# A change to a kernel

A Trainium2 kernel in raw Bass. Each change is traced through the code before it is run; then its result is given, and at the end why.

## The inputs

The reference program's inputs, by name, type and shape:

~~~text
x: float32 [6250, 48]
src: int32 [206250]
dst: int32 [206250]
edge_attr_40: float32 [206250, 40]
edge_weight: float32 [206250]
node_type_119: int32 [6250]
node_vec: float32 [6250]
L0_gnn_W1: float32 [48, 40]
L0_gnn_b1: float32 [48]
L0_gnn_W2: float32 [48, 48]
L0_gnn_b2: float32 [48]
L0_gnn_emb: float32 [119, 32]
L0_gnn_adaptW: float32 [32, 32]
L0_gnn_gamma: float32 [48]
L0_gnn_beta: float32 [48]
~~~

## The kernel

This version passes the check below. Parts that the changes do not touch are left out, as marked.

~~~python
import math
from contextlib import ExitStack
import concourse.bass as bass
from concourse import mybir
N, H, R, NEL, GE = 6250, 48, 40, 119, 32
E = 206250
P = 128
NB = -(-N // P)
T = 8
G = -(-E // (P * T))
EP = G * P * T
C = G * T
TBL = H + 1 + NEL
MW = H + 1
PW = 3 * MW
REC = (PW + 1) // 2 + 1
NA, NBL = 7, 8
J = 16
ZB = 7
ZL = 4
# ... lines 21 to 31 stand in the diff
def build(nc, x, src, src_rows, dst_rows, weight, ea, z_nodes, z_row, mult_nodes,
          w1t, b1, w2t, b2, embt, adaptwt, gamma, beta, table, node_rows, sorted_rec, out):
    f32, bf16 = mybir.dt.float32, mybir.dt.bfloat16
    i32, u32 = mybir.dt.int32, mybir.dt.uint32
    ALU, ACT, AX = mybir.AluOpType, mybir.ActivationFunctionType, mybir.AxisListType
    ctx = ExitStack()
    with ctx:
        def sb(name, shape, dt):
            return ctx.enter_context(nc.sbuf_tensor(name, shape, dt))
        def sem(name):
            return ctx.enter_context(nc.semaphore(name))
        bank4 = ctx.enter_context(nc.psum_tensor("banks0_3", [P, 4 * 512], f32))
        bank = [bank4[:, 512 * i:512 * (i + 1)] for i in range(4)] +\
            [ctx.enter_context(nc.psum_tensor(f"bank{i}", [P, 512], f32)) for i in range(4, 8)]
        src_i = sb("src_i", [P, C], i32)
        hi_i = sb("hi_i", [P, C], i32)
# ... lines 48 to 54 stand in the diff
        tb = big1[:, :].bitcast(bf16).rearrange("p (b k c) -> p b k c", k=3, c=TBL)
        iota_f = sb("iota_f", [P, P], f32)
        iota_p = sb("iota_p", [P, 1], f32)
        ident_f = sb("ident_f", [P, P], f32)
        before_b = sb("before_b", [P, P], bf16)
        ones_b = sb("ones_b", [P, P], bf16)
        ones_f = sb("ones_f", [P, P], f32)
        row_i = sb("row_i", [P, 1], i32)
        row_a = sb("row_a", [P, 2], i32)
# ... lines 64 to 70 stand in the diff
        embt_s = sb("embt_s", [GE, NEL], f32)
        adwt_s = sb("adwt_s", [GE, GE], f32)
        pt_s = sb("pt_s", [GE, NEL], f32)
        at_s = sb("at_s", [NEL, NEL], f32)
        z_i = sb("z_i", [P, NB], i32)
# ... lines 76 to 78 left out
        low_g = sb("low_g", [GP, GB], f32)
        high_g = sb("high_g", [GP, GB], f32)
        fits = sb("fits", [GP, GB], f32)
        low_dg = sb("low_dg", [GP, GB, GP], f32)
        fit_all = sb("fit_all", [P, 2], f32)
# ... lines 84 to 93 stand in the diff
        tmp_f = sb("tmp_f", [P, NB], f32)
        ends = sb("ends", [P, NB], f32)
        shift = sb("shift", [P, NB + 1], f32)
        item_no = sb("item_no", [P, IB], f32)
# ... lines 98 to 107 stand in the diff
        pos_t = [sb(f"pos_t{u}", [P, T], u32) for u in range(2)]
        eat_s = sb("eat_s", [2 * R, 512], f32)
# ... lines 110 to 123 left out
        rec3_all = sb("rec3_all", [P, S3 * K3 * REC], f32)
        rec3 = [rec3_all[:, u * K3 * REC:(u + 1) * K3 * REC].rearrange("p (t c) -> p t c", c=REC)
                for u in range(S3)]
        oh3_all = sb("oh3_all", [P, 2 * K3 * P], f32)
        oh3 = [oh3_all[:, u * K3 * P:(u + 1) * K3 * P].bitcast(bf16)[:, 0:K3 * P]
# ... lines 129 to 134 left out
        oh_a = big1[:, 0:C * NA // 2].bitcast(bf16).rearrange("p (g a j) -> p g a j", a=NA, j=J)
        oh_b = big2[:, 0:C * NBL // 2].bitcast(bf16).rearrange("p (b c) -> p b c", b=NBL)
# ... lines 137 to 142 left out
               .rearrange("p (k e) -> p k e", k=2) for u in range(2)]
        dst_g, src_g = (big1[0:GP, 8192 + o:8192 + o + GB * P * T].bitcast(i32)
# ... lines 145 to 150 stand in the diff
        xn = big1[:, SW:SW + NB * H].rearrange("p (b c) -> p b c", c=H)
        y1 = big1[:, SW + NB * H:SW + 2 * NB * H].rearrange("p (b c) -> p b c", c=H)
        rec_b = [a[:, :, :].bitcast(bf16)[:, :, 0:PW].rearrange("p t (k c) -> p t k c", k=3) for a in rec_t]
        xb = work[:, 0:NB * H].rearrange("p (b c) -> p b c", c=H)
# ... lines 155 to 161 stand in the diff
            z_ready zs_ready base_moved eat_psum eat_ready
# ... lines 163 to 169 stand in the diff
        win_in = [sem(f"win_in{u}") for u in range(2)]
# ... lines 171 to 176 stand in the diff
            return ap.unsqueeze(ap.ndim).to_broadcast(list(ap.shape) + [n])
        def over_mid(ap, n):
            return ap.unsqueeze(1).to_broadcast([ap.shape[0], n] + list(ap.shape[1:]))
# ... lines 180 to 194 stand in the diff
            sp.dma_start(src_i[:, :], src).then_inc(s["src_in"], 16)
            sp.dma_start(dst_g, dst_rows.rearrange("(g b p) t -> g b (p t)", b=GB, p=P).bitcast(i32))\
# ... lines 197 to 205 left out
            sp.wait_ge(s["rows_b_ready"], GB)
            sp.dma_start(node_rows.rearrange("(g b) e -> g (b e)", b=GB),
                         rows_b[:, :, :, :].rearrange("g b k e -> g (b k e)")).then_inc(s["row_table_out"], 16)
            def attributes(i, u, first):
                g = 2 * i + u
                if not first:
                    sp.wait_ge(s["eat_psum"], g - 1)
                sp.dma_start(ea_t[u][:, :], ea[bass.ds(g * P, P), :]).then_inc(ea_in[u], 16)
                if not first:
                    sp.wait_ge(s["oht_ready"], g - 1)
                sp.dma_start(row_t[u], node_rows[bass.ds(g, 1), :].rearrange("a e -> (a e)")
                             .partition_broadcast(P)).then_inc(row_in[u], 16)
# ... lines 218 to 229 left out
            def window(i, u, first, low):
                g = 2 * i + u
                if low is not None:
                    if not first:
                        sp.wait_ge(s["win_psum"], g - 1)
                    sp.dma_start(win_t[u][:, 0, :], table[bass.ds(low, P), :]).then_inc(win_in[u], 16)
                else:
                    if not first:
                        sp.wait_ge(rows_in[u], P * i)
                    sp.dma_start(dst_t[u][:, :], dst_rows[bass.ds(g * P, P), :]).then_inc(idx_in[u], 16)
# ... lines 240 to 271 stand in the diff
            full = N // P
            end = HALVES[0][1]
            sp.dma_start(out[0:end * P, :].rearrange("(b p) c -> p b c", p=P),
                         y2[:, 0:end, :]).then_inc(s["out_done"], 16)
            sp.wait_ge(s["y_ready"], 2)
            sp.dma_start(out[end * P:full * P, :].rearrange("(b p) c -> p b c", p=P),
                         y2[:, end:full, :]).then_inc(s["out_done"], 16)
            sp.dma_start(out[full * P:N, :], y2[0:N - full * P, full, :]).then_inc(s["out_done"], 16)
            sp.wait_ge(s["out_done"], 48)
        @block.gpsimd
        def _(pool):
            step = [0]
            def link(ins):
                step[0] += 1
                ins.then_inc(s["pool_step"], 1)
                pool.wait_ge(s["pool_step"], step[0])
            def iota(t, pattern, cm):
                link(pool.iota(t, pattern, base=0, channel_multiplier=cm, allow_small_or_imprecise_dtypes=True))
            iota(iota_f[:, :], [[1, P]], 0)
            iota(iota_p[:, :], [[0, 1]], 1)
# ... lines 292 to 298 stand in the diff
                link(pool.memset(rec_t[u][:, :, :], 0.0))
            link(pool.memset(hid_s[2 * H:2 * H + 1, :], 1.0))
            link(pool.memset(half_pi[:, :], math.pi / 2))
            link(pool.memset(ident_f[:, :], 0.0))
            link(pool.memset(before_b[:, :], 1.0))
            link(pool.affine_select(out=ident_f[:, :], in_=ident_f[:, :], compare_op=ALU.not_equal, fill=1.0,
                                    base=0, pattern=[[-1, P]], channel_multiplier=1))
            link(pool.affine_select(out=before_b[:, :], in_=before_b[:, :], compare_op=ALU.is_gt, fill=0.0,
                                    base=0, pattern=[[1, P]], channel_multiplier=-1))
            pool.memset(w1bd[:, :], 0.0).then_inc(s["consts_ready"], 1)
            pool.memset(w2bd[:, :], 0.0).then_inc(s["consts_ready"], 1)
            def gather(i, u):
                pool.wait_ge(idx_in[u], 16 * i + 16)
                pool.sem_inc(s["pool_turn"], 1)
# ... lines 313 to 316 left out
            def scatter(i, u):
# ... lines 318 to 321 left out
                pool.sem_inc(s["pool_turn"], 1)
                for t in range(T):
                    pool.indirect_dma_start(sorted_rec, bass.IndirectOffsetOnAxis(ap=pos_t[u][:, t:t + 1], axis=0),
# ... lines 325 to 330 stand in the diff
                    scatter(i, 0)
                    scatter(i, 1)
            with pool.Else():
                gather(0, 0)
                gather(0, 1)
                with pool.Fori(0, HALF - 1) as i:
                    scatter(i, 0)
                    gather(i + 1, 0)
                    scatter(i, 1)
# ... lines 340 to 350 stand in the diff
                pool.wait_ge(s["part_ready"], j + 1)
                if not first or u:
                    pool.wait_ge(s["part_added"], j)
                pool.sem_inc(s["pool_turn"], 1)
                dest = big1[:, bass.ds(b * PW, PW)]
                pool.tensor_tensor(dest, dest, part3[u % 2][:, :], ALU.add).then_inc(s["part_added"], 1)
# ... lines 357 to 362 left out
        def _(act):
            act.wait_ge(s["consts_ready"], 2)
# ... lines 365 to 374 left out
            act.activation(pt_s[:, :], bank[1][0:GE, 0:NEL], ACT.Copy).then_inc(s["pt_ready"], 1)
            act.wait_ge(s["at_psum"], 1)
            act.activation(at_s[:, :], bank[1][0:NEL, 128:128 + NEL], ACT.Copy).then_inc(s["at_ready"], 1)
# ... lines 378 to 380 left out
            def adapt_rows(i):
                for k in range(ZB):
                    act.wait_ge(s["rows_psum"], ZB * i + k + 1)
                    act.activation(tb[:, bass.ds(i * ZB + k, 1), :, MW:TBL].rearrange("p b k c -> p (b k) c"),
                                   bank[1 + k][:, 0:3 * NEL].rearrange("p (k c) -> p k c", k=3),
                                   ACT.Copy).then_inc(s["rows_ready"], 1)
            act.wait_ge(s["x_in"], 16)
            def split(h, k):
# ... lines 389 to 395 stand in the diff
            adapt_rows(3)
            act.wait_ge(s["rows_b_ready"], GB)
            for k in range(3):
                split(1, k)
                adapt_rows(ZL + k)
            def group(i, u, first):
                g = 2 * i + u
                prev = not first or u > 0
                act.wait_ge(s["eat_psum"], g + 1)
                if prev:
                    act.wait_ge(s["hid_psum"], g)
                act.activation(eat_s[:, :], mlp_bank[0:2 * R, :], ACT.Copy).then_inc(s["eat_ready"], 1)
                act.wait_ge(s["hid_psum"], g + 1)
                if prev:
                    act.wait_ge(s["gate_psum"], g)
                act.activation(hid_s[0:2 * H, :], mlp_bank[0:2 * H, :], ACT.Silu,
                               bias=b1c[:, :]).then_inc(s["hid_ready"], 1)
            def parts(i, u, first):
                g = 2 * i + u
                if not first:
                    act.wait_ge(rec_out[u], P * i)
# ... lines 417 to 430 left out
            with act.Fori(2, HALF) as i:
                group(i, 0, False)
                parts(i - 1, 1, False)
                group(i, 1, False)
                parts(i, 0, False)
            parts(HALF - 1, 1, False)
            def item(i, u, first, more):
# ... lines 438 to 444 stand in the diff
                act.activation(part3[v][:, :], bank[v][:, 0:PW], ACT.Copy).then_inc(s["part_ready"], 1)
                if v and more:
                    load_chunk(act, u, c)
            for u in range(S3):
# ... lines 449 to 454 left out
            for n in range(2):
                for h, (first_b, end) in enumerate(HALVES):
                    act.wait_ge(s["centred_ready"], 2 * n + h + 1)
                    act.activation(sq[:, first_b:end], y1[:, first_b:end], ACT.Square).then_inc(s["sq_ready"], 1)
                act.wait_ge(s["var_ready"], n + 1)
                act.activation(stat[1][:, :], stat[0][:, :], ACT.Sqrt).then_inc(s["std_ready"], 1)
        @block.vector
        def _(dve):
            step = [0]
            def link(ins):
                step[0] += 1
                ins.then_inc(s["dve_step"], 1)
                dve.wait_ge(s["dve_step"], step[0])
# ... lines 468 to 473 left out
            for a in range(NA):
                nc.vector.tensor_scalar(oh_a[:, :, a, :], dig_a.rearrange("p (g j) -> p g j", j=J), float(a), None,
                                        ALU.is_equal)\
                    .then_inc(s["hist_in"], 1)
            for b in range(NBL):
                nc.vector.tensor_scalar(oh_b[:, b, :], dig_b, float(b), None, ALU.is_equal)\
                    .then_inc(s["hist_in"], 1)
            dve.wait_ge(s["hist_in"], NA + NBL)
# ... lines 482 to 485 left out
            dve.wait_ge(s["consts_ready"], 2)
# ... lines 487 to 493 left out
            link(nc.vector.tensor_reduce(low_g[:, :], dst_g, AX.X, ALU.min))
            link(nc.vector.tensor_reduce(high_g[:, :], dst_g, AX.X, ALU.max))
            link(nc.vector.tensor_scalar(low_g[:, :], low_g[:, :], float((NB - 1) * P), None, ALU.min))
            link(nc.vector.tensor_tensor(high_g[:, :], high_g[:, :], low_g[:, :], ALU.subtract))
# ... lines 498 to 508 stand in the diff
            def left_x(h, k):
                dve.wait_ge(s["split_ready"], 3 * h + k + 1)
                first_b, end = HALVES[h]
                nc.vector.tensor_tensor(xm[:, first_b:end, :], xm[:, first_b:end, :], tb[:, first_b:end, k, 0:MW], ALU.subtract)\
# ... lines 513 to 519 left out
            link(nc.vector.tensor_tensor(at_r[:, :], at_s[:, :], at3[:, 0, :], ALU.subtract))
            link(nc.vector.tensor_copy(at3[:, 1, :], at_r[:, :]))
            link(nc.vector.tensor_tensor(at_r[:, :], at_r[:, :], at3[:, 1, :], ALU.subtract))
# ... lines 523 to 533 stand in the diff
            nc.vector.tensor_copy(low_i[:, :], bank[0][0:1, 64:64 + G]).then_inc(s["windows_ready"], 1)
            nc.vector.tensor_copy(windowed[:, :], fit_all[0:1, 1:2]).then_inc(s["windows_ready"], 1)
            left_x(0, 1)
            types(3)
            dve.wait_ge(s["srcg_in"], 16)
            link(nc.vector.tensor_scalar(src_g, src_g, P - 1, None, ALU.bitwise_and))
# ... lines 540 to 548 stand in the diff
            types(ZL + 2)
            nc.vector.tensor_scalar(z_b[:, :], z_i[:, :], float(-ZBIAS), float(1 << ZSHIFT), ALU.add, ALU.mult)\
                .then_inc(s["zb_ready"], 1)
            dve.wait_ge(s["cos_ready"], 1)
            link(nc.vector.tensor_scalar(cutw[:, :], cutw[:, :], 1.0, 0.5, ALU.add, ALU.mult))
# ... lines 554 to 587 stand in the diff
                    dve.wait_ge(s["place_psum"], g - 1)
                nc.vector.tensor_tensor(oh_hi[u][:, :, :], over_last(hi_i[:, bass.ds(g * T, T)], NB),
                                        over_mid(iota_f[:, 0:NB], T), ALU.is_equal).then_inc(s["hi_ready"], 1)
                dve.wait_ge(row_in[u], 16 * i + 16)
                if again:
# ... lines 593 to 605 stand in the diff
                dve.wait_ge(s["place_i_ready"], g + 1)
                if again:
                    dve.wait_ge(rec_out[u], P * i)
                nc.vector.tensor_scalar(pos_t[u][:, :].bitcast(i32), place_i[:, :], (1 << ZSHIFT) - 1, None,
# ... lines 610 to 623 left out
            def message(g, i, u):
# ... lines 625 to 639 left out
                nc.vector.tensor_tensor(two(wh_s[:, :, :]), win_bank[:, :, :, 0:H],
                                        two(over_last(wm[:, :], H)), ALU.mult).then_inc(s["wh_ready"], 1)
# ... lines 642 to 645 left out
            def left(g, u):
                dve.wait_ge(s["part0_ready"], g + 1)
                dve.wait_ge(s["msg_ready"], g + 1)
                nc.vector.tensor_tensor(msg_r[:, :, :], msg_s[:, :, :], rec_b[u][:, :, 0, :], ALU.subtract)\
                    .then_inc(s["left_ready"], 1)
            def last_part(g, u):
                dve.wait_ge(s["part1_ready"], g + 1)
# ... lines 653 to 667 stand in the diff
            places(0, 0)
# ... lines 669 to 682 stand in the diff
            link(nc.vector.tensor_tensor(xb, xn, over_mid(bet[:, :], NB), ALU.add))
            def item(i, u, first):
                j = S3 * i + u
                v = u % 2
                dve.wait_ge(rec3_in[u], 16 * i + 16)
# ... lines 688 to 694 stand in the diff
            with dve.Fori(1, ITEMS // S3) as i:
                for u in range(S3):
                    item(i, u, False)
            dve.wait_ge(s["part_added"], ITEMS)
# ... lines 699 to 705 left out
            def norm(y, n):
                link(nc.vector.reduce_sum(stat[0][:, :], y, axis=AX.X))
                link(nc.vector.tensor_scalar(stat[0][:, :], stat[0][:, :], 1.0 / H, None, ALU.mult))
                for first_b, end in HALVES:
                    nc.vector.tensor_tensor(y[:, first_b:end], y[:, first_b:end], over_last(stat[0][:, first_b:end], H),
                                            ALU.subtract).then_inc(s["centred_ready"], 1)
                for h, (first_b, end) in enumerate(HALVES):
                    dve.wait_ge(s["centred_ready"], 2 * n + 2)
                    dve.wait_ge(s["sq_ready"], 2 * n + h + 1)
                    link(nc.vector.reduce_sum(stat[0][:, first_b:end], sq[:, first_b:end], axis=AX.X))
                nc.vector.tensor_scalar(stat[0][:, :], stat[0][:, :], 1.0 / H, EPS, ALU.mult, ALU.add)\
                    .then_inc(s["var_ready"], 1)
                dve.wait_ge(s["std_ready"], n + 1)
# ... lines 719 to 724 left out
            for first_b, end in HALVES:
                nc.vector.tensor_tensor(y2[:, first_b:end], y1[:, first_b:end], over_last(stat[0][:, first_b:end], H), ALU.mult)\
                    .then_inc(s["y_ready"], 1)
# ... lines 728 to 754 stand in the diff
            pe.wait_ge(s["at3_ready"], 1)
            def types(i, first):
# ... lines 757 to 764 left out
            with pe.Fori(1, NB // ZB) as i:
# ... lines 766 to 778 stand in the diff
                pe.wait_ge(ea_in[u], 16 * i + 16)
                if prev:
                    pe.wait_ge(s["hid_ready"], g)
                for k in range(T // 2):
                    last = nc.tensor.transpose(mlp_bank[0:2 * R, k * P:(k + 1) * P],
                                               ea_t[u][:, 2 * R * k:2 * R * (k + 1)], ident_f[:, :])
                last.then_inc(s["eat_psum"], 1)
                pe.wait_ge(s["hi_ready"], g + 1)
                if prev:
                    pe.wait_ge(s["base_moved"], g)
# ... lines 789 to 800 left out
                for t in range(T):
                    last = nc.tensor.matmul(count_bank, ones_b[:, :], oh_hi[u][:, t, :],
                                            start=t == 0, stop=t == T - 1)
                last.then_inc(s["place_psum"], 1)
# ... lines 805 to 813 left out
                for t in range(T):
                    for k in range(3):
                        last = nc.tensor.matmul(win_bank[:, t // 2, t % 2, :], oht[u][:, 1, t::T],
                                                win_t[u][:, 0 if windowed else t, k * TBL:(k + 1) * TBL],
                                                start=k == 0, stop=k == 2)
                last.then_inc(s["win_psum"], 1)
# ... lines 820 to 822 left out
                for k in range(T // 2):
                    last = nc.tensor.matmul(gate_psum[:, 2 * H * k:2 * H * (k + 1)], hid_s[:, k * P:(k + 1) * P],
                                            w2bd[:, :], start=True, stop=True)
                last.then_inc(s["gate_psum"], 1)
# ... lines 827 to 840 stand in the diff
                pe.wait_ge(s["oh3_ready"], j + 1)
                if not first or u >= 2:
                    pe.wait_ge(s["part_ready"], j - 1)
                for t in range(K3):
                    last = nc.tensor.matmul(bank[v][:, 0:PW], oh3[v][:, t, :],
                                            rec3[u][:, t, :].bitcast(bf16)[:, 0:PW],
                                            start=t == 0, stop=t == K3 - 1)
                last.then_inc(s["part_psum"], 1)
# ... lines 849 to 898 left out
~~~

## The check

Each version is built for the chip and then run in the instruction-level simulator with its race detector on. The run must end, and the outputs must be finite and agree with the reference within bounds. A version can fail by a data race, a semaphore race, a deadlock, NaN or inf, wrong values, a read of memory that it has not written, or a refusal by the build. The simulator fills memory that was never written with NaN and refuses most reads of bytes that still belong to an earlier tile.

## Change 1, to the kernel above

~~~diff
--- before.py
+++ after.py
@@ -21,11 +21,17 @@
 K3 = 8
 CH = EP // (P * K3)
 CSHIFT = (P * K3).bit_length() - 1
+PA = 37
+GA = 2 * PA
+STARTS = (0, GA, G)
+EARLY = G - GA - 2
+assert K3 == T and EARLY >= GA + NB
 IB = 4
-IP = -(-(CH + NB) // IB)
+IP = -(-(G - GA + NB) // IB)
 GB, GP = 2, G // 2
 ZSHIFT, ZBIAS = 18, 64
 ITEMS = IB * IP
+assert EARLY <= ITEMS
 S3 = 6
 CUTOFF = 6.0
 EPS = 1e-5
@@ -48,7 +54,6 @@
         src_f = sb("src_f", [P, C], f32)
         dist = sb("dist", [P, C], f32)
         rows_b = sb("rows_b", [GP, GB, 2, P * T], bf16)
-        own_row = sb("own_row", [GP, P * T], f32)
         cutw = sb("cutw", [P, C], f32)
         big1 = sb("big1", [P, NB * 3 * TBL // 2], f32)
         big2 = sb("big2", [P, 6464], f32)
@@ -64,7 +69,7 @@
         row_af = sb("row_af", [P, 2], f32)
         under_f = sb("under_f", [P, NBL, NB + 1], f32)
         same_j = sb("same_j", [P, J], f32)
-        diag = sb("diag", [NA * J, NBL, J], f32)
+        diag = sb("diag", [NA * J, 2, NBL, J], f32)
         w1bd = sb("w1bd", [2 * R, 2 * H], f32)
         w2bd = sb("w2bd", [2 * H + 1, 2 * H], f32)
         b1c = sb("b1c", [2 * H, 1], f32)
@@ -84,10 +89,11 @@
         low_i = sb("low_i", [1, G], i32)
         windowed = sb("windowed", [1, 1], i32)
         mult_s = sb("mult_s", [P, NB], f32)
-        digits = sb("digits", [NA * J, NBL], f32)
-        base = sb("base", [P, NB + 1], f32)
+        digits = sb("digits", [NA * J, 2, NBL], f32)
+        starts = sb("starts", [P, 2, NB + 1], f32)
+        base = sb("base", [P, NB], f32)
         half_pi = sb("half_pi", [P, 1], f32)
-        base_i = sb("base_i", [P, NB + 1], i32)
+        starts_i = sb("starts_i", [P, 2, NB + 1], i32)
         first_c = sb("first_c", [P, NB], f32)
         last_c = sb("last_c", [P, NB], f32)
         tmp_i = sb("tmp_i", [P, NB], i32)
@@ -98,10 +104,10 @@
         past = sb("past", [P, IB, NB], f32)
         past_d = sb("past_d", [P, IB, NB], f32)
         item_v = sb("item_v", [P, 2, IB], f32)
-        item_dg = sb("item_dg", [IP, 2, IB, IP], f32)
-        item_low = sb("item_low", [P, ITEMS], f32)
-        item_bkt = sb("item_bkt", [1, ITEMS], i32)
-        item_chk = sb("item_chk", [1, ITEMS], i32)
+        item_dg = sb("item_dg", [IP, 2, 2, IB, IP], f32)
+        item_low = sb("item_low", [P, 2 * ITEMS], f32)
+        item_bkt = sb("item_bkt", [1, 2 * ITEMS], i32)
+        item_chk = sb("item_chk", [1, 2 * ITEMS], i32)
         ea_t = [sb(f"ea_t{u}", [P, T * R], f32) for u in range(2)]
         dst_t = [sb(f"dst_t{u}", [P, T], u32) for u in range(2)]
         rec_t = [sb(f"rec_t{u}", [P, T, REC], f32) for u in range(2)]
@@ -145,6 +151,7 @@
                         .rearrange("p (b e) -> p b e", b=GB) for o in (0, GB * P * T))
         row_t = [a[:, 0:P * T].bitcast(bf16) for a in (src_i, dist)]
         zoh = big2[0:NEL, 0:NB * P // 2].bitcast(bf16)
+        own_row = rec3_all[0:GP, 2560:2560 + P * T]
         xm = rec3_all[:, 0:NB * MW].rearrange("p (b c) -> p b c", c=MW)
         SW = (NB + 1) * PW
         sums = big1[:, 0:SW].rearrange("p (b k c) -> p b k c", k=3, c=MW)
@@ -155,7 +162,7 @@
         y2 = big2[:, 0:NB * H].rearrange("p (b c) -> p b c", c=H)
         sq = big2[:, 2560:2560 + NB * H].rearrange("p (b c) -> p b c", c=H)
         names = """src_in dist_in consts_in z_in zrow_in x_in dstg_in srcg_in table_out row_table_out rows_b_ready
-            pool_turn pool_step consts_ready dve_step hist_in hist_ready digits_ready base_psum base_read
+            pool_turn dve_turn pool_step consts_ready dve_step hist_in hist_ready digits_ready base_psum base_read
             pt_psum pt_ready at_psum at_ready at3_ready zoh_ready rows_psum rows_ready split_ready left_x_ready
             zb_ready dist_clip cos_ready cutw_ready hilo_ready low_ready low_psum windows_ready
             hi_ready oht_ready place_psum place_picked place_f_ready place_i_ready pos_ready
@@ -163,7 +170,7 @@
             hid_psum hid_ready gate_psum gate_ready win_psum adapt_ready wm_ready wh_ready
             msg_ready part0_ready left_ready part1_ready rec_ready side_ready items_diag item_psum items_ready
             oh3_ready part_psum part_ready part_added sums_zero xn_in gb_in
-            centred_ready sq_ready var_ready std_ready y_ready out_done""".split()
+            early_oh_ready early_psum early_added centred_ready sq_ready var_ready std_ready y_ready out_done""".split()
         s = {n: sem(n) for n in names}
         ea_in = [sem(f"ea_in{u}") for u in range(2)]
         idx_in = [sem(f"idx_in{u}") for u in range(2)]
@@ -171,6 +178,7 @@
         row_in = [sem(f"row_in{u}") for u in range(2)]
         rows_in = [sem(f"rows_in{u}") for u in range(2)]
         rec_out = [sem(f"rec_out{u}") for u in range(2)]
+        early_in = [sem(f"early_in{u}") for u in range(2)]
         rec3_in = [sem(f"rec3_in{u}") for u in range(S3)]
         block = ctx.enter_context(nc.Block())
         def over_last(ap, n):
@@ -180,15 +188,16 @@
         win_bank = bank4[:, :].rearrange("p (k c) -> p k c", k=T // 2)[:, :, 0:2 * TBL]\
             .rearrange("p k (t c) -> p k t c", t=2)
         mlp_bank, gate_psum, place_psum = bank[4], bank[5], bank[7]
+        hist = [bank[0][0:NA * J, J * NBL * h:J * NBL * (h + 1)] for h in range(2)]
         gate_bank = gate_psum[:, 0:T * H].rearrange("p (t c) -> p t c", c=H)
         place_bank = place_psum[:, 0:T * NB].rearrange("p (t c) -> p t c", c=NB)
         count_bank = place_psum[:, T * NB:(T + 1) * NB]
         HALF = G // 2
         def chunk_of(eng, j):
             return eng.value_load(item_chk[0:1, bass.ds(j, 1)], min_val=0, max_val=CH - 1)
-        def load_chunk(eng, u, c):
+        def load_chunk(eng, u, c, signal=None):
             eng.dma_start(rec3[u][:, :, :], sorted_rec[bass.ds(c * (P * K3), P * K3), :]
-                          .rearrange("(p t) c -> p t c", t=K3)).then_inc(rec3_in[u], 16)
+                          .rearrange("(p t) c -> p t c", t=K3)).then_inc(signal or rec3_in[u], 16)
         HALVES = ((0, ZL * ZB), (ZL * ZB, NB))
         @block.sync
         def _(sp):
@@ -240,32 +249,46 @@
             def lows(i):
                 return [sp.value_load(low_i[0:1, bass.ds(i + u * GP, 1)], min_val=0, max_val=(NB - 1) * P)
                         for u in range(2)]
+            sp.wait_ge(s["items_ready"], 2)
             sp.wait_ge(s["windows_ready"], 2)
             fast = sp.value_load(windowed[0:1, 0:1], min_val=0, max_val=1)
             sp.wait_ge(s["table_out"], 32)
+            def group(i, u, low, early, first_early=False):
+                attributes(i, u, False)
+                window(i, u, False, low)
+                if early:
+                    m = 2 * i + u - (GA + 2)
+                    c = chunk_of(sp, m)
+                    if first_early:
+                        for v in range(2):
+                            sp.wait_ge(rec_out[v], 16 * T * PA)
+                    else:
+                        sp.wait_ge(s["early_psum"], m - 1)
+                    load_chunk(sp, u, c, early_in[u])
+            def groups(low_of):
+                for u, low in enumerate(low_of(0)):
+                    window(0, u, True, low)
+                with sp.Fori(1, PA + 1) as i:
+                    for u, low in enumerate(low_of(i)):
+                        group(i, u, low, False)
+                for u, low in enumerate(low_of(PA + 1)):
+                    group(PA + 1, u, low, True, True)
+                with sp.Fori(PA + 2, HALF) as i:
+                    for u, low in enumerate(low_of(i)):
+                        group(i, u, low, True)
             with sp.If(fast > 0):
-                for u, low in enumerate(lows(0)):
-                    window(0, u, True, low)
-                with sp.Fori(1, HALF) as i:
-                    for u, low in enumerate(lows(i)):
-                        attributes(i, u, False)
-                        window(i, u, False, low)
+                groups(lows)
             with sp.Else():
-                for u in range(2):
-                    window(0, u, True, None)
-                with sp.Fori(1, HALF) as i:
-                    for u in range(2):
-                        attributes(i, u, False)
-                        window(i, u, False, None)
+                groups(lambda i: (None, None))
             sp.dma_start(xn, x.rearrange("(b p) c -> p b c", p=P)).then_inc(s["xn_in"], 16)
-            sp.wait_ge(s["items_ready"], 2)
-            first_chunks = [chunk_of(sp, u) for u in range(S3)]
+            first_chunks = [chunk_of(sp, ITEMS + u) for u in range(S3)]
+            sp.wait_ge(s["early_psum"], EARLY)
             for u in range(2):
                 sp.wait_ge(rec_out[u], 16 * T * HALF)
             for u, c in enumerate(first_chunks):
                 load_chunk(sp, u, c)
             with sp.Fori(1, ITEMS // S3) as i:
-                for u, c in [(u, chunk_of(sp, S3 * i + u)) for u in range(0, S3, 2)]:
+                for u, c in [(u, chunk_of(sp, ITEMS + S3 * i + u)) for u in range(0, S3, 2)]:
                     sp.wait_ge(s["part_psum"], S3 * i + u - S3 + 1)
                     load_chunk(sp, u, c)
             sp.wait_ge(s["y_ready"], 1)
@@ -292,7 +315,7 @@
             iota(row_i[:, :], [[0, 1]], 1)
             iota(under_f[:, :, :], [[-1, NBL], [1, NB + 1]], 0)
             iota(item_no[:, :], [[IP, IB]], 1)
-            iota(own_row[:, :], [[1, P], [0, T]], 0)
+            iota(own_row, [[1, P], [0, T]], 0)
             link(pool.memset(ones_b[:, :], 1.0))
             link(pool.memset(ones_f[:, :], 1.0))
             for u in range(2):
@@ -325,6 +348,8 @@
                                             rec_t[u][:, t, :], None).then_inc(rec_out[u], 16)
             pool.wait_ge(s["windows_ready"], 2)
             pool.wait_ge(s["table_out"], 32)
+            pool.memset(big1[:, 0:SW], 0.0).then_inc(s["sums_zero"], 1)
+            pool.wait_ge(s["items_ready"], 2)
             fast = pool.value_load(windowed[0:1, 0:1], min_val=0, max_val=1)
             with pool.If(fast > 0):
                 with pool.Fori(0, HALF) as i:
@@ -340,11 +365,9 @@
                     gather(i + 1, 1)
                 scatter(HALF - 1, 0)
                 scatter(HALF - 1, 1)
-            pool.memset(big1[:, 0:SW], 0.0).then_inc(s["sums_zero"], 1)
-            pool.wait_ge(s["sums_zero"], 1)
-            pool.wait_ge(s["items_ready"], 1)
+            pool.wait_ge(s["early_added"], EARLY)
             def buckets(i):
-                return [pool.value_load(item_bkt[0:1, bass.ds(S3 * i + u, 1)], min_val=0, max_val=NB)
+                return [pool.value_load(item_bkt[0:1, bass.ds(ITEMS + S3 * i + u, 1)], min_val=0, max_val=NB)
                         for u in range(S3)]
             def add_item(i, u, first, b):
                 j = S3 * i + u
@@ -389,7 +412,7 @@
                 act.wait_ge(s["left_x_ready"], 2 * h + k + 1)
                 first_b, end = HALVES[h]
                 act.activation(tb[:, first_b:end, k, 0:MW], xm[:, first_b:end, :], ACT.Copy).then_inc(s["split_ready"], 1)
-            act.wait_ge(s["digits_ready"], 1)
+            act.wait_ge(s["digits_ready"], 2)
             for k in range(3):
                 split(0, k)
                 adapt_rows(k)
@@ -438,7 +461,7 @@
                 j = S3 * i + u
                 v = u % 2
                 if v and more:
-                    c = chunk_of(act, j + S3)
+                    c = chunk_of(act, ITEMS + j + S3)
                 act.wait_ge(s["part_psum"], j + 1)
                 if not first or u >= 2:
                     act.wait_ge(s["part_added"], j - 1)
@@ -498,11 +521,11 @@
             link(nc.vector.tensor_scalar(fits[:, :], high_g[:, :], float(P), None, ALU.is_lt))
             nc.vector.tensor_tensor(low_dg[:, :, :], over_last(low_g[:, :], GP), over_mid(ident_f[0:GP, 0:GP], GB),
                                     ALU.mult).then_inc(s["low_ready"], 1)
-            dve.wait_ge(s["hist_ready"], 1)
-            link(nc.vector.tensor_tensor(diag[:, :, :],
-                                         bank[0][0:NA * J, 0:J * NBL].rearrange("p (b j) -> p b j", b=NBL),
-                                         over_mid(same_j[0:NA * J, :], NBL), ALU.mult))
-            nc.vector.reduce_sum(digits[:, :], diag[:, :, :], axis=AX.X).then_inc(s["digits_ready"], 1)
+            dve.wait_ge(s["hist_ready"], 2)
+            for h in range(2):
+                link(nc.vector.tensor_tensor(diag[:, h], hist[h].rearrange("p (b j) -> p b j", b=NBL),
+                                             over_mid(same_j[0:NA * J, :], NBL), ALU.mult))
+                nc.vector.reduce_sum(digits[:, h, :], diag[:, h], axis=AX.X).then_inc(s["digits_ready"], 1)
             def types(i):
                 nc.vector.tensor_scalar(zoh[:, i * ZB * P:(i + 1) * ZB * P], zrow_i[:, i * ZB * P:(i + 1) * ZB * P],
                                         iota_p[0:NEL, :], None, ALU.is_equal).then_inc(s["zoh_ready"], 1)
@@ -523,11 +546,14 @@
             nc.vector.tensor_copy(at3[:, 2, :], at_r[:, :]).then_inc(s["at3_ready"], 1)
             types(1)
             dve.wait_ge(s["base_psum"], 1)
-            nc.vector.tensor_copy(base[:, :], bank[0][:, 256:256 + NB + 1]).then_inc(s["base_read"], 1)
+            for h in range(2):
+                nc.vector.tensor_scalar(starts[:, h, :], bank[0][:, 256 + 64 * h:256 + 64 * h + NB + 1],
+                                        float(STARTS[h] * P * T), None, ALU.add).then_inc(s["base_read"], 1)
             left_x(0, 0)
             types(2)
-            dve.wait_ge(s["base_read"], 1)
-            link(nc.vector.tensor_copy(base_i[:, :], base[:, :]))
+            dve.wait_ge(s["base_read"], 2)
+            link(nc.vector.tensor_copy(starts_i[:, :, :], starts[:, :, :]))
+            link(nc.vector.tensor_copy(base[:, :], starts[:, 0, 0:NB]))
             dve.wait_ge(s["low_psum"], 1)
             link(nc.vector.reduce_sum(fit_all[:, 0:1], bank[0][:, 0:GB], axis=AX.X))
             link(nc.vector.tensor_scalar(fit_all[:, 1:2], fit_all[:, 0:1], G - 0.5, None, ALU.is_gt))
@@ -540,9 +566,9 @@
             link(nc.vector.tensor_copy(rows_b[:, :, 0, :], src_g))
             for b in range(GB):
                 link(nc.vector.scalar_tensor_tensor(loc_g[:, b, :], dst_g[:, b, :], low_g[:, b:b + 1],
-                                                    own_row[:, :], ALU.subtract, ALU.subtract))
+                                                    own_row, ALU.subtract, ALU.subtract))
                 nc.vector.scalar_tensor_tensor(rows_b[:, b, 1, :], loc_g[:, b, :], fit_all[0:GP, 1:2],
-                                               own_row[:, :], ALU.mult, ALU.add).then_inc(s["rows_b_ready"], 1)
+                                               own_row, ALU.mult, ALU.add).then_inc(s["rows_b_ready"], 1)
             types(ZL)
             types(ZL + 1)
             left_x(1, 0)
@@ -554,34 +580,37 @@
             nc.vector.scalar_tensor_tensor(cutw[:, :], dist[:, :], CUTOFF, cutw[:, :],
                                            ALU.is_lt, ALU.mult).then_inc(s["cutw_ready"], 1)
             left_x(1, 1)
-            link(nc.vector.tensor_scalar(tmp_i[:, :], base_i[:, 0:NB], CSHIFT, None, ALU.arith_shift_right))
-            link(nc.vector.tensor_scalar(first_c[:, :], tmp_i[:, :], float(CH - 1), None, ALU.min))
-            link(nc.vector.tensor_scalar(tmp_f[:, :], base[:, 1:NB + 1], -1.0, None, ALU.add))
-            link(nc.vector.tensor_copy(tmp_i[:, :], tmp_f[:, :]))
-            link(nc.vector.tensor_scalar(tmp_i[:, :], tmp_i[:, :], CSHIFT, None, ALU.arith_shift_right))
-            link(nc.vector.tensor_copy(tmp_f[:, :], tmp_i[:, :]))
-            link(nc.vector.tensor_tensor(last_c[:, :], tmp_f[:, :], first_c[:, :], ALU.max))
-            link(nc.vector.tensor_tensor(last_c[:, :], last_c[:, :], first_c[:, :], ALU.subtract))
-            link(nc.vector.tensor_scalar(last_c[:, :], last_c[:, :], 1.0, None, ALU.add))
-            link(nc.vector.tensor_tensor_scan(ends[:, :], ones_f[:, 0:NB], last_c[:, :], 0.0, ALU.mult, ALU.add))
-            link(nc.vector.tensor_tensor(tmp_f[:, :], last_c[:, :], ends[:, :], ALU.subtract))
-            link(nc.vector.tensor_tensor(first_c[:, :], first_c[:, :], tmp_f[:, :], ALU.add))
-            link(nc.vector.memset(shift[:, :], 0.0))
-            link(nc.vector.tensor_tensor(shift[:, 0:NB - 1], first_c[:, 1:NB], first_c[:, 0:NB - 1], ALU.subtract))
-            link(nc.vector.tensor_tensor(past[:, :, :], over_mid(ends[:, :], IB), over_last(item_no[:, :], NB),
-                                         ALU.is_le))
-            link(nc.vector.tensor_tensor(past_d[:, :, :], past[:, :, :], over_mid(shift[:, 0:NB], IB), ALU.mult))
-            link(nc.vector.reduce_sum(item_v[:, 0, :], past[:, :, :], axis=AX.X))
-            link(nc.vector.reduce_sum(item_v[:, 1, :], past_d[:, :, :], axis=AX.X))
-            link(nc.vector.tensor_tensor(item_v[:, 1, :], item_v[:, 1, :], item_no[:, :], ALU.add))
-            link(nc.vector.tensor_scalar(item_v[:, 1, :], item_v[:, 1, :], float(CH - 1), None, ALU.min))
-            for w in range(2):
-                nc.vector.tensor_tensor(item_dg[:, w], over_last(item_v[0:IP, w, :], IP),
-                                        over_mid(ident_f[0:IP, 0:IP], IB), ALU.mult).then_inc(s["items_diag"], 1)
+            for h in range(2):
+                link(nc.vector.tensor_scalar(tmp_i[:, :], starts_i[:, h, 0:NB], CSHIFT, None, ALU.arith_shift_right))
+                link(nc.vector.tensor_scalar(first_c[:, :], tmp_i[:, :], float(STARTS[h + 1] - 1), None, ALU.min))
+                link(nc.vector.tensor_scalar(tmp_f[:, :], starts[:, h, 1:NB + 1], -1.0, None, ALU.add))
+                link(nc.vector.tensor_copy(tmp_i[:, :], tmp_f[:, :]))
+                link(nc.vector.tensor_scalar(tmp_i[:, :], tmp_i[:, :], CSHIFT, None, ALU.arith_shift_right))
+                link(nc.vector.tensor_copy(tmp_f[:, :], tmp_i[:, :]))
+                link(nc.vector.tensor_tensor(last_c[:, :], tmp_f[:, :], first_c[:, :], ALU.max))
+                link(nc.vector.tensor_tensor(last_c[:, :], last_c[:, :], first_c[:, :], ALU.subtract))
+                link(nc.vector.tensor_scalar(last_c[:, :], last_c[:, :], 1.0, None, ALU.add))
+                link(nc.vector.tensor_tensor_scan(ends[:, :], ones_f[:, 0:NB], last_c[:, :], 0.0, ALU.mult, ALU.add))
+                link(nc.vector.tensor_tensor(tmp_f[:, :], last_c[:, :], ends[:, :], ALU.subtract))
+                link(nc.vector.tensor_tensor(first_c[:, :], first_c[:, :], tmp_f[:, :], ALU.add))
+                link(nc.vector.memset(shift[:, :], 0.0))
+                link(nc.vector.tensor_tensor(shift[:, 0:NB - 1], first_c[:, 1:NB], first_c[:, 0:NB - 1], ALU.subtract))
+                link(nc.vector.tensor_tensor(past[:, :, :], over_mid(ends[:, :], IB), over_last(item_no[:, :], NB),
+                                             ALU.is_le))
+                link(nc.vector.tensor_tensor(past_d[:, :, :], past[:, :, :], over_mid(shift[:, 0:NB], IB), ALU.mult))
+                link(nc.vector.reduce_sum(item_v[:, 0, :], past[:, :, :], axis=AX.X))
+                link(nc.vector.reduce_sum(item_v[:, 1, :], past_d[:, :, :], axis=AX.X))
+                link(nc.vector.tensor_tensor(item_v[:, 1, :], item_v[:, 1, :], item_no[:, :], ALU.add))
+                link(nc.vector.tensor_scalar(item_v[:, 1, :], item_v[:, 1, :], float(STARTS[h]),
+                                             float(STARTS[h + 1] - 1), ALU.add, ALU.min))
+                for w in range(2):
+                    nc.vector.tensor_tensor(item_dg[:, w, h], over_last(item_v[0:IP, w, :], IP),
+                                            over_mid(ident_f[0:IP, 0:IP], IB), ALU.mult).then_inc(s["items_diag"], 1)
+                dve.wait_ge(s["items_diag"], 2 * h + 2)
             dve.wait_ge(s["item_psum"], 2)
-            link(nc.vector.tensor_scalar(item_low[:, :], bank[6][:, 0:ITEMS], float(P), None, ALU.mult))
-            nc.vector.tensor_copy(item_bkt[:, :], bank[6][0:1, 0:ITEMS]).then_inc(s["items_ready"], 1)
-            nc.vector.tensor_copy(item_chk[:, :], bank[7][0:1, 0:ITEMS]).then_inc(s["items_ready"], 1)
+            link(nc.vector.tensor_scalar(item_low[:, :], bank[6][:, 0:2 * ITEMS], float(P), None, ALU.mult))
+            nc.vector.tensor_copy(item_bkt[:, :], bank[6][0:1, 0:2 * ITEMS]).then_inc(s["items_ready"], 1)
+            nc.vector.tensor_copy(item_chk[:, :], bank[7][0:1, 0:2 * ITEMS]).then_inc(s["items_ready"], 1)
             dve.wait_ge(s["cutw_ready"], 1)
             def one_hots(g, i, u, again):
                 if again:
@@ -593,13 +622,16 @@
                     dve.wait_ge(s["win_psum"], g - 1)
                 nc.vector.tensor_scalar(oht[u].rearrange("p k e -> p (k e)"), row_t[u], iota_p[:, :], None,
                                         ALU.is_equal).then_inc(s["oht_ready"], 1)
-            def places(g, u):
+            def places(g, u, part_ends=False):
                 dve.wait_ge(s["hi_ready"], g + 1)
                 dve.wait_ge(s["place_psum"], g + 1)
                 nc.vector.tensor_tensor(picked[:, :, :], place_bank, oh_hi[u][:, :, :], ALU.mult)\
                     .then_inc(s["place_picked"], 1)
-                nc.vector.tensor_tensor(base[:, 0:NB], base[:, 0:NB], count_bank, ALU.add)\
-                    .then_inc(s["base_moved"], 1)
+                if part_ends:
+                    nc.vector.tensor_copy(base[:, :], starts[:, 1, 0:NB]).then_inc(s["base_moved"], 1)
+                else:
+                    nc.vector.tensor_tensor(base[:, :], base[:, :], count_bank, ALU.add)\
+                        .then_inc(s["base_moved"], 1)
                 dve.wait_ge(s["place_picked"], g + 1)
                 nc.vector.reduce_sum(place_f[:, :], picked[:, :, :], axis=AX.X).then_inc(s["place_f_ready"], 1)
             def pos_out(g, i, u, again):
@@ -653,15 +685,39 @@
                 dve.wait_ge(s["left_ready"], g + 1)
                 nc.vector.tensor_tensor(rec_b[u][:, :, 2, :], msg_r[:, :, :], rec_b[u][:, :, 1, :], ALU.subtract)\
                     .then_inc(s["rec_ready"], 1)
-            def turn(i, u, slot_used, one_hots_too=True):
+            def early_one_hots(i, u, first):
+                m = 2 * i + u - (GA + 2)
+                dve.wait_ge(early_in[u], 16 * (i - PA))
+                if not first:
+                    dve.wait_ge(s["early_psum"], m - 1)
+                nc.vector.scalar_tensor_tensor(oh3[u][:, :, :], over_mid(iota_f[:, :], K3),
+                                               item_low[:, bass.ds(m, 1)], over_last(rec3[u][:, :, REC - 1], P),
+                                               ALU.add, ALU.is_equal).then_inc(s["early_oh_ready"], 1)
+            def early_add(m, b, prev=True):
+                dve.wait_ge(s["early_psum"], m + 1)
+                if prev:
+                    dve.wait_ge(s["early_added"], m)
+                dest = big1[:, bass.ds(b * PW, PW)]
+                dve.sem_inc(s["dve_turn"], 1)
+                nc.vector.tensor_tensor(dest, dest, bank[6][:, 0:PW], ALU.add).then_inc(s["early_added"], 1)
+            def bucket_of(m):
+                return dve.value_load(item_bkt[0:1, bass.ds(m, 1)], min_val=0, max_val=NB)
+            def turn(i, u, slot_used=True, one_hots_too=True, part_ends=False, early=0):
                 g, n, nu = 2 * i + u, 2 * i + u + 1, 1 - u
+                m = g - (GA + 2)
+                if early > 1:
+                    b = bucket_of(m - 1)
+                if early:
+                    early_one_hots(i, u, early < 3)
                 if one_hots_too:
                     one_hots(g + 2, i + 1, u, True)
                 message(g, i, u)
-                places(n, nu)
+                places(n, nu, part_ends)
                 pos_out(g, i, u, slot_used)
                 left(g, u)
                 places_out(n, True)
+                if early > 1:
+                    early_add(m - 1, b, early > 2)
                 last_part(g, u)
             one_hots(0, 0, 0, False)
             one_hots(1, 0, 1, False)
@@ -669,14 +725,28 @@
             places_out(0, False)
             turn(0, 0, False)
             turn(0, 1, False)
-            with dve.Fori(1, HALF - 1) as i:
-                turn(i, 0, True)
-                turn(i, 1, True)
-            turn(HALF - 1, 0, True, one_hots_too=False)
+            with dve.Fori(1, PA - 1) as i:
+                turn(i, 0)
+                turn(i, 1)
+            turn(PA - 1, 0, part_ends=True)
+            turn(PA - 1, 1)
+            turn(PA, 0)
+            turn(PA, 1)
+            dve.wait_ge(s["sums_zero"], 1)
+            turn(PA + 1, 0, early=1)
+            turn(PA + 1, 1, early=2)
+            with dve.Fori(PA + 2, HALF - 1) as i:
+                turn(i, 0, early=3)
+                turn(i, 1, early=3)
+            turn(HALF - 1, 0, one_hots_too=False, early=3)
+            b = [bucket_of(m) for m in (EARLY - 2, EARLY - 1)]
+            early_one_hots(HALF - 1, 1, False)
             message(G - 1, HALF - 1, 1)
             pos_out(G - 1, HALF - 1, 1, True)
             left(G - 1, 1)
             last_part(G - 1, 1)
+            early_add(EARLY - 2, b[0])
+            early_add(EARLY - 1, b[1])
             dve.wait_ge(s["win_psum"], G)
             dve.wait_ge(s["xn_in"], 16)
             dve.wait_ge(s["gb_in"], 32)
@@ -688,7 +758,7 @@
                 if not first or u >= 2:
                     dve.wait_ge(s["part_psum"], j - 1)
                 nc.vector.scalar_tensor_tensor(oh3[v][:, :, :], over_mid(iota_f[:, :], K3),
-                                               item_low[:, bass.ds(j, 1)], over_last(rec3[u][:, :, REC - 1], P),
+                                               item_low[:, bass.ds(ITEMS + j, 1)], over_last(rec3[u][:, :, REC - 1], P),
                                                ALU.add, ALU.is_equal).then_inc(s["oh3_ready"], 1)
             for u in range(S3):
                 item(0, u, True)
@@ -728,27 +798,29 @@
         @block.tensor
         def _(pe):
             pe.wait_ge(s["hist_in"], NA + NBL)
-            hist = bank[0][0:NA * J, 0:J * NBL]
-            def count(c, start, stop):
-                return nc.tensor.matmul(hist, oh_a[:, c].rearrange("p a j -> p (a j)"), oh_b[:, :, c * J:(c + 1) * J],
+            def count(h, c, start, stop):
+                return nc.tensor.matmul(hist[h], oh_a[:, c].rearrange("p a j -> p (a j)"), oh_b[:, :, c * J:(c + 1) * J],
                                         start=start, stop=stop)
-            for c in range(C // J):
-                last = count(c, c == 0, c == C // J - 1)
-            last.then_inc(s["hist_ready"], 1)
+            for h in range(2):
+                first, stop = STARTS[h] * T // J, STARTS[h + 1] * T // J
+                for c in range(first, stop):
+                    last = count(h, c, c == first, c == stop - 1)
+                last.then_inc(s["hist_ready"], 1)
             pe.wait_ge(s["consts_in"], 16 * 10)
             nc.tensor.matmul(bank[1][0:GE, 0:NEL], adwt_s[:, :], embt_s[:, :], start=True, stop=True)\
                 .then_inc(s["pt_psum"], 1)
             pe.wait_ge(s["pt_ready"], 1)
             nc.tensor.matmul(bank[1][0:NEL, 128:128 + NEL], pt_s[:, :], embt_s[:, :], start=True, stop=True)\
                 .then_inc(s["at_psum"], 1)
-            pe.wait_ge(s["digits_ready"], 1)
-            for b in range(NBL):
-                last = nc.tensor.matmul(bank[0][:, 256:256 + NB + 1],
-                                        digits[:, b:b + 1].to_broadcast([NA * J, P]), under_f[0:NA * J, b, :],
-                                        start=b == 0, stop=b == NBL - 1)
+            pe.wait_ge(s["digits_ready"], 2)
+            for h in range(2):
+                for b in range(NBL):
+                    last = nc.tensor.matmul(bank[0][:, 256 + 64 * h:256 + 64 * h + NB + 1],
+                                            digits[:, h, b:b + 1].to_broadcast([NA * J, P]),
+                                            under_f[0:NA * J, b, :], start=b == 0, stop=b == NBL - 1)
             last.then_inc(s["base_psum"], 1)
             pe.wait_ge(s["low_ready"], 1)
-            pe.wait_ge(s["base_read"], 1)
+            pe.wait_ge(s["base_read"], 2)
             nc.tensor.matmul(bank[0][:, 0:GB], ones_f[0:GP, :], fits[:, :], start=True, stop=True)
             nc.tensor.matmul(bank[0][:, 64:64 + G], ones_f[0:GP, :], low_dg[:, :, :], start=True, stop=True)\
                 .then_inc(s["low_psum"], 1)
@@ -766,13 +838,22 @@
                 types(i, False)
             pe.wait_ge(s["rows_ready"], NB)
             for w in range(2):
-                pe.wait_ge(s["items_diag"], w + 1)
-                nc.tensor.matmul(bank[6 + w][:, 0:ITEMS], ones_f[0:IP, :],
-                                 item_dg[:, w].rearrange("p b c -> p (b c)"), start=True, stop=True)\
+                pe.wait_ge(s["items_diag"], w + 3)
+                nc.tensor.matmul(bank[6 + w][:, 0:2 * ITEMS], ones_f[0:IP, :],
+                                 item_dg[:, w].rearrange("p h b c -> p (h b c)"), start=True, stop=True)\
                     .then_inc(s["item_psum"], 1)
             pe.wait_ge(s["items_ready"], 2)
             pe.wait_ge(s["windows_ready"], 2)
             pe.wait_ge(s["zb_ready"], 1)
+            def early_item(m, u, prev=True):
+                pe.wait_ge(s["early_oh_ready"], m + 1)
+                if prev:
+                    pe.wait_ge(s["early_added"], m)
+                for t in range(K3):
+                    last = nc.tensor.matmul(bank[6][:, 0:PW], oh3[u][:, t, :],
+                                            rec3[u][:, t, :].bitcast(bf16)[:, 0:PW],
+                                            start=t == 0, stop=t == K3 - 1)
+                last.then_inc(s["early_psum"], 1)
             def group(i, u, first, windowed):
                 g = 2 * i + u
                 prev = not first or u > 0
@@ -827,14 +908,23 @@
             def groups(windowed):
                 group(0, 0, True, windowed)
                 group(0, 1, True, windowed)
-                with pe.Fori(1, HALF) as i:
+                with pe.Fori(1, PA + 1) as i:
                     group(i, 0, False, windowed)
                     group(i, 1, False, windowed)
+                group(PA + 1, 0, False, windowed)
+                group(PA + 1, 1, False, windowed)
+                early_item(0, 0, False)
+                with pe.Fori(PA + 2, HALF) as i:
+                    group(i, 0, False, windowed)
+                    early_item(2 * i - (GA + 3), 1)
+                    group(i, 1, False, windowed)
+                    early_item(2 * i - (GA + 2), 0)
             fast = pe.value_load(windowed[0:1, 0:1], min_val=0, max_val=1)
             with pe.If(fast > 0):
                 groups(True)
             with pe.Else():
                 groups(False)
+            early_item(EARLY - 1, 1)
             def item(i, u, first):
                 j = S3 * i + u
                 v = u % 2
~~~

### Trace

1. Hunks in order.
 - Constants: PA, GA, STARTS, EARLY, and a smaller IP.
 - own_row moves into rec3_all. diag, digits, item_dg, item_low, item_bkt and item_chk gain a half index. base becomes [P, NB]; starts and starts_i are new.
 - New semaphores: dve_turn, early_oh_ready, early_psum, early_added, early_in.
 - hist becomes two slices of bank 0. load_chunk takes a signal.
 - SP loop gains early chunk loads; late loads are offset by ITEMS.
 - Pool: the memset of big1 moves before the loop; a new early_added wait.
 - ACT: digits_ready 2, chunk offset.
 - DVE: two histograms, two item lists, part_ends, early one-hots and adds.
 - PE: two count chains, two base chains, a wider item matmul, early_item into bank 6.

2. Constants. G = 202, HALF = 101, GA = 74, EARLY = 126, IP = ceil(177/4) = 45, ITEMS = 180. The asserts read 8 == 8, 126 >= 123, 126 <= 180. The item matmul has 360 columns, under the 512 of a bank that the Trainium skill's PSUM page allows. ITEMS // S3 = 30 exactly. SBUF loses own_row (4096 bytes) and gains roughly 512 in diag and 864 in item_dg, with smaller changes elsewhere. Net space shrinks.

3. Does own_row fit its new place? REC = 75, so rec3_all has 3600 columns; own_row takes 2560 to 3584 and xm takes 0 to 2401. The iota is linked, so DVE's `consts_ready` wait covers it. rec3[4] and rec3[5], which overlap own_row, are loaded only after the main loop, long after `rows_b_ready`. Hidden lines 129 to 134 could hold other views; no printed line overlaps.

4. Two histograms. c runs 0..36 and 37..100 (74*8/16 = 37). hist[0] is columns 0..127 of bank 0, hist[1] 128..255. The second chain's start clears written-bits, not data, as the PSUM page says, and the first chain is finished. DVE waits `hist_ready` 2. The base chains write columns 256..305 and 320..369 after `digits_ready` 2, so no reader is still in bank 0. `low_psum` matmuls wait `base_read` 2, which follows both tensor_scalar reads.

5. Position bases. starts[:, 1] adds 75776, so part 1 begins at chunk 74. base is copied from starts[:, 0] after `base_read` 2. turn(36, 0, part_ends=True) calls places(73): group 73 is picked with the old base, then base takes starts[:, 1] for group 74. PE's group 74 waits `base_moved` 74, so it reads the new base. The copy is after `place_psum` 74, so group 73's matmul has finished reading.

6. Item lists. The shift sum telescopes to first chunk minus item number relative to bucket 0, so adding STARTS[h] gives chunk 74 onward in part 1; the clamps are 73 and 201. Real items are at most 74+48 = 122 and 128+48 = 176; fillers take bucket 49, and big1's sums have 50 blocks. Is item_v overwritten before its diagonals are read? `dve.wait_ge(s["items_diag"], 2 * h + 2)` stands between. PE waits 3 then 4: h0w0, h0w1, h1w0, h1w1 give 1..4 in order on one FIFO engine, so w = 0 has both halves at 3.

7. Early memset of big1[:, 0:7350]. Pool waits `table_out` 32, so the DMA out of tb has finished; dst_g and src_g start at 8192; oh_a was read before `hist_ready`. xn starts at column 7350, where the sums end. DVE waits `sums_zero` 1 before its first add. Where oht, work and message buffers live is in hidden lines 137 to 142 and nearby; if one lay in this range the memset would hurt, and no printed line says it does.

8. Is part 0 in DRAM before it is read? SP waits `rec_out[v]` >= 16*8*37 = 4736 for both v. Could iteration 37's scatters fill the count early, the hazard the DMA page describes for two transfers on one semaphore? ACT's parts(37, u) waits `rec_out[u]` >= 128*37 = 4736 before rewriting the record, and DVE's pos_out waits the same, so scatter 37 cannot issue before that count is complete. Ordered.

9. First trips. SP group 76: attributes wait eat_psum 75 and oht_ready 75, window waits win_psum 75 in the fast branch, then rec_out, then load m = 0 into rec3[0]. DVE turn(38, 0): `early_in[0]` >= 16 and one-hot m = 0. PE finishes group 77, whose places(77) is in that same turn, then early_item(0) needs early_oh_ready 1. DVE turn(38, 1): bucket_of(0), one-hot 1, message 77, places(78) (PE group 78 comes after early_item(0)), early_add(0) waits early_psum 1. No cycle.

10. Next trip. SP group(39, 0), m = 2, waits early_psum 1. DVE turn(39, 0) waits early_in[0] >= 32. PE: group 78, early_item(1) needs early_oh_ready 2 and early_added 1, both from turn(38, 1); then group 79, needed by places(79); then early_add(1) waits early_psum 2. PE's early_item(2) needs early_added 2 from that turn, before group 80, which places(80) in turn(39, 1) wants. No circle here either.

11. Last trip. Turn(99, 1) adds m = 122; PE's i = 100 runs group 200, early_item(123) needing early_added 123, group 201, early_item(124). Turn(100, 0) makes one-hot 124 and adds 123. One-hot 125 waits early_in[1] >= 16*63; SP's i runs 38..100, which is 63 loads. early_add(124) releases early_item(125) with early_added 125, then early_add(125). Pool's wait for 126 is met.

12. Reuse. oh3[u] and rec3[u] of item m wait early_psum m-1, which is the end of item m-2 on the same slot. Bank 6 is rewritten only after early_added m, and main-loop banks printed are 0 to 5 and 7; hidden lines could use bank 6 but none shown does. Hidden views over oh3_all's unused half or whole (lines 129 to 142) would matter too.

13. Does DVE read item_bkt without waiting on items_ready? The first bucket_of is in turn(38, 1), after early_in[0], whose load SP issued only after `items_ready` 2. The chain closes it. The add takes one PSUM input and one SBUF input, both fp32, which the VectorE allows. Items in the late phase start oh3 only after early_psum 126, and SP waits the same before reloading rec3.

14. Loads of chunks 0..73 run while scatters write positions from 75776 up. Real addresses are disjoint. A checker treating an indirect scatter as the whole tensor could object; the Trainium skill does not say.

15. Weighing: no printed line gives a certain fault. The riskiest new access is SP's early load of sorted_rec during later scatters, closed by the rec_out 4736 wait together with ACT's P * i wait and disjoint halves. Remaining doubt lies in hidden aliases of big1 and oh3_all. The forecast is that the version should pass; a data race is the next likeliest.

Verdict before the run: it passes the check (chance of passing: 73 in 100).

### Result

The version passed the check.

## Why change 1 passed

A near version failed with a data race:

~~~text
PsumBankConflict: PSUM bank conflict (core 0): DVE READ(banks0_3) and the earlier PE WRITE(banks0_3) both use PSUM bank 0, partitions 0-31, and nothing orders them: the earlier instruction is PE instruction #101 and engine DVE is only synchronized with PE instructions through #37.
Prior Instruction I-3303 :  PE Matmult out=[dt.float32@banks0_3_set+128:[[2048, 112], [1, 128]]] in=[dt.bfloat16@big2_set+1600:[[12928, 128], [1616, 8], [1, 16]], dt.bfloat16@big1_set+11200:[[24696, 128], [1, 112]]] start_tensor_calc=False stop_tensor_calc=True tile_size=(128, 128) tile_position=(0, 0)  update:S[hist_ready]++1
[cut]
~~~

From that version to this one:

~~~diff
--- before.py
+++ after.py
@@ -522,6 +522,6 @@
             nc.vector.tensor_tensor(low_dg[:, :, :], over_last(low_g[:, :], GP), over_mid(ident_f[0:GP, 0:GP], GB),
                                     ALU.mult).then_inc(s["low_ready"], 1)
+            dve.wait_ge(s["hist_ready"], 2)
             for h in range(2):
-                dve.wait_ge(s["hist_ready"], h + 1)
                 link(nc.vector.tensor_tensor(diag[:, h], hist[h].rearrange("p (b j) -> p b j", b=NBL),
                                              over_mid(same_j[0:NA * J, :], NBL), ALU.mult))
~~~

The place where the near version broke is the doubled histogram. `hist` puts both halves in bank 0: columns 0 to 127 for `h = 0`, 128 to 255 for `h = 1`. PE fills them one after the other, 37 matmuls and then 64, and increments `hist_ready` after each.

The near version waited `dve.wait_ge(s["hist_ready"], h + 1)` inside the loop, so DVE could read `hist[0]` while PE was still writing `hist[1]`. Its message shows this. PE instruction #101, the last of 37 + 64 matmuls, writes `banks0_3_set+128`, while DVE "is only synchronized with PE instructions through #37", the end of the first half. The columns differ, but the bank is shared.

The Trainium skill's PSUM page gives the rule: two engines on one bank and 32-partition quadrant collide even at disjoint columns, so guard by bank.

Here `dve.wait_ge(s["hist_ready"], 2)` stands before the loop, so both chains end before either read. PE's later writes to bank 0 wait `digits_ready` 2, incremented only after both linked reads, and then `base_read` 2.

The other new overlap, chunk loads during later scatters, is held by SP's `rec_out` wait of `16 * T * PA` = 4736 on each slot, in a part of `sorted_rec` that later positions (75776 and up) do not touch.

The trace in hindsight. Step 4 decided the near version's case: it has "DVE waits `hist_ready` 2", with chains 0..36 and 37..100. It did not say that an earlier read of the first half would collide with the second chain in bank 0; that risk was closed without being named, and step 15 chose the early load instead.

Recounted and right: step 8's 4736, step 9's m = 0 at group 76, step 11's 63 loads for slot 1 and last item 125.

Steps 7 and 12 rested on left-out lines for views over `big1`, `oh3_all` and bank 6; step 14 left open how a checker treats the indirect scatter. The pass settles these for this simulator run only. On a chip: not run.

To carry over. When one PSUM result is split into two accumulation chains in the same bank and quadrant, check that a reader of the first half on another engine waits for the second chain too, or that the second chain waits for that reader, since the collision rule goes by bank and quadrant and not by column.
